# A change to a kernel

A Trainium2 kernel in raw Bass. Each change is traced through the code before it is run; then its result is given, and at the end why.

## The inputs

The reference program's inputs, by name, type and shape:

~~~text
L0_attn_hidden_state: float32 [8, 256, 128]
L0_attn_attention_mask: int32 [4, 256]
L0_attn_w_q: float32 [128, 128]
L0_attn_w_k: float32 [128, 128]
L0_attn_w_v: float32 [128, 128]
L0_attn_w_o: float32 [128, 128]
L0_ffn_ln1_g: float32 [128]
L0_ffn_ln1_b: float32 [128]
L0_ffn_attn_w: float32 [128, 128]
L0_ffn_ln2_g: float32 [128]
L0_ffn_ln2_b: float32 [128]
L0_ffn_gate_w: float32 [8, 128]
L0_ffn_gate_proj: float32 [8, 512, 128]
L0_ffn_up_proj: float32 [8, 512, 128]
L0_ffn_down_proj: float32 [8, 128, 512]
~~~

## The kernel

This version passes the check below. Parts that the changes do not touch are left out, as marked.

~~~python
from contextlib import ExitStack
import concourse.bass as bass
from concourse import mybir
P = 128
F32 = mybir.dt.float32
BF16 = mybir.dt.bfloat16
U32 = mybir.dt.uint32
I32 = mybir.dt.int32
ALU = mybir.AluOpType
ACT = mybir.ActivationFunctionType
AX = mybir.AxisListType
EPS = 1e-5
HEADS = 16
HD = 8
# ... lines 15 to 17 left out
EXPERTS = 8
TOP = 2
LAG = 2
RING = 4
ROW = 132
C_IDENT, C_UPPER, C_ONES, C_IOTA, C_REGION, C_DEST = 0, 128, 256, 384, 400, 416
C_LOWER, C_STEP, C_TILE, C_PAD, C_SHARE, C_END = 424, 488, 504, 544, 676, 684
class Batch:
    def __init__(self, n, parity, pair):
        self.n, self.parity, self.pair = n, parity, pair
    def plus(self, d):
        p = self.parity + d
        return Batch(self.n + d, p % 2, self.pair + p // 2)
def fixed(n):
    return Batch(n, n % 2, n // 2)
class Tile:
    def __init__(self, n, slot, round_):
        self.n, self.slot, self.parity, self.round = n, slot, slot % 2, round_
    def plus(self, d):
        s = self.slot + d
        return Tile(self.n + d, s % RING, self.round + s // RING)
def fixed_tile(n):
    return Tile(n, n % RING, n // RING)
def block_kernel(nc, x, wqk, wv, wo, attn_w, gate_w, norms, gate_up, down, consts, out):
    NB, S, D = x.shape
    QT = S // P
    NT = NB * QT
    TOKENS = NB * S
    INTER = down.shape[1] // EXPERTS
    IC = INTER // P
    REGION = TOKENS + P
# ... lines 49 to 54 left out
    xs = nc.dram_tensor("routed_rows", [EXPERTS * REGION + P, ROW], F32, kind="Internal").ap()
# ... lines 56 to 58 left out
    with ctx:
        def sb(name, shape, dt=F32):
            return ctx.enter_context(nc.sbuf_tensor(name, shape, dt))
        def bank(name):
            return ctx.enter_context(nc.psum_tensor(name, [P, 512], F32))
        def sem(name):
            return ctx.enter_context(nc.semaphore(name))
        cst = sb("cst", [P, C_END])
        ident = cst[:, C_IDENT:C_IDENT + P]
        iota8 = cst[:, C_IOTA:C_IOTA + 16].rearrange("p (t e) -> p t e", e=EXPERTS)
        region_base = cst[:, C_REGION:C_REGION + 16]
        ident_b = sb("ident_b", [P, P], BF16)
# ... lines 71 to 76 stand in the diff
        wqk_sb = sb("wqk_sb", [P, 2, P])
        wv_sb = sb("wv_sb", [P, P])
        wo_sb = sb("wo_sb", [P, P])
        attn_w_sb = sb("attn_w_sb", [P, P])
        gate_w_sb = sb("gate_w_sb", [P, EXPERTS])
        norms_sb = sb("norms_sb", [P, 4])
        x_sb = sb("x_sb", [P, NT, D])
        x2_sb = sb("x2_sb", [P, NT, D])
        h_sb = sb("h_sb", [P, NT, D])
        x_st = sb("x_st", [P, NT, 6])
        x_mv = sb("x_mv", [P, NT, 2])
        x_ve = sb("x_ve", [P, NT])
# ... lines 89 to 94 left out
        stacks = sb("stacks", [P, 2, 2, HEADS, S], BF16)
        q_stack, k_stack = stacks[:, 0], stacks[:, 1]
# ... lines 97 to 99 left out
        v_aug = sb("v_aug", [P, 2, QT, HEADS, 32])
# ... lines 101 to 125 left out
        rows = sb("rows", [P, 2, QT, TOP, ROW])
# ... lines 127 to 130 left out
        chosen = sb("chosen", [P, TOP, QT, EXPERTS])
        chosen_b = sb("chosen_b", [P, 2, QT, EXPERTS], BF16)
        in_batch = sb("in_batch", [P, EXPERTS], BF16)
        before = sb("before", [P, 2, EXPERTS], BF16)
        gap = sb("gap", [P, QT])
        gap_e = sb("gap_e", [P, QT])
# ... lines 137 to 143 stand in the diff
        n_tiles = sb("n_tiles", [P, EXPERTS])
        tile_lo = sb("tile_lo", [P, EXPERTS, EXPERTS])
        tile_end = sb("tile_end", [P, EXPERTS])
# ... lines 147 to 155 left out
        rows_in = sb("rows_in", [P, RING, ROW])
        w_now = sb("w_now", [P, 2, 2 * INTER])
        rT = sb("rT", [P, 2, P])
        silu = sb("silu", [P, 2, INTER])
        hidT = sb("hidT", [P, 2, INTER])
# ... lines 161 to 175 stand in the diff
        s_cst, s_wqk, s_wvo, s_wffn = sem("consts_in"), sem("wqk_in"), sem("small_weights_in"), sem("ffn_weights_in")
# ... lines 177 to 182 stand in the diff
        s_parts = [sem("parts_in_dram_0"), sem("parts_in_dram_1")]
        s_stack = [[sem(f"stack_in_{p}{f}") for f in range(2)] for p in range(2)]
        s_v_ps, s_v = sem("v_in_psum"), sem("v_in_sbuf")
        s_smax_ps, s_smax = sem("max_scores_in_psum"), sem("max_found")
        s_sh_hi, s_sh, s_shT_ps, s_shT = sem("shift_high"), sem("shift_low"), sem("shiftT_in_psum"), sem("shiftT_in_sbuf")
        s_shin = [sem("shift_rows_in_0"), sem("shift_rows_in_1")]
        s_sexp_ps, s_exp, s_pv = sem("exp_scores_in_psum"), sem("probs_ready"), sem("pv_group_done")
        s_u = sem("pv_bank_copied")
        s_uT, s_den, s_ctx = sem("ctx_tile_in_psum"), sem("denominators_inverted"), sem("ctx_tile_ready")
        s_ctxT_ps, s_ctxT, s_y_ps, s_y = sem("ctxT_in_psum"), sem("ctxT_in_sbuf"), sem("y_in_psum"), sem("y_in_sbuf")
        s_yst, s_ymv, s_yve, s_yr, s_yn, s_x2 = sem("y_stats"), sem("y_mean_var"), sem("y_var_eps"), sem("y_rstd"), sem("y_normed"), sem("x2_ready")
        s_zst, s_zmv, s_zve, s_zr, s_z, s_zn = sem("x2_stats"), sem("x2_mean_var"), sem("x2_var_eps"), sem("x2_rstd"), sem("z_ready"), sem("z_normed")
        s_znT_ps, s_znT, s_aw_ps, s_h = sem("znT_in_psum"), sem("znT_in_sbuf"), sem("attn_w_in_psum"), sem("h_ready")
        s_hst, s_hmv, s_hve, s_hr, s_hn = sem("h_stats"), sem("h_mean_var"), sem("h_var_eps"), sem("h_rstd"), sem("h_normed")
        s_tT_ps, s_tT, s_lg_ps, s_lg = sem("tT_in_psum"), sem("tT_in_sbuf"), sem("logits_in_psum"), sem("logits_in_sbuf")
        s_top, s_idx, s_oh, s_chb, s_inb, s_bef = sem("top_values"), sem("top_indices"), sem("one_hots"), sem("chosen_bf16"), sem("batch_counted"), sem("counts_before")
        s_gap, s_gape, s_gaps, s_w0, s_w1 = sem("logit_gap"), sem("gap_exp"), sem("gap_sum"), sem("weight_0"), sem("weight_1")
        s_pl_ps, s_pl, s_slot = sem("places_in_psum"), sem("chosen_places_in_sbuf"), sem("slots_ready")
        s_hn2, s_dst = sem("rows_copied"), sem("destinations_written")
        s_scat = [sem("rows_scattered_0"), sem("rows_scattered_1")]
        s_cnt_ps, s_tab = sem("counts_in_psum"), sem("table_step")
        s_pad = sem("padding_written")
        s_rin = [sem(f"rows_in_{i}") for i in range(RING)]
        s_wn, s_rT_ps, s_rT = sem("expert_weights_placed"), sem("rowsT_in_psum"), sem("rowsT_in_sbuf")
# ... lines 207 to 216 stand in the diff
        def tile_at(b, t):
            return at(b.n * QT + t)
        def scattered(b):
            return SCATTER * (b.pair + 1) + 16 * b.parity
        def wait(eng, s, value, own=False):
            if not isinstance(value, int) or value > 0:
                eng.wait_ge(s, value)
                if own and not isinstance(value, int):
                    eng.nop(nofuse=True)
        def pipeline(eng, step):
            step(fixed(-1), a=True, m=True, e=False, c=False, d=False, first=True)
            step(fixed(0), a=True, m=True, e=True, c=False, d=False)
# ... lines 229 to 234 left out
            step(fixed(NB), a=False, m=False, e=False, c=True, d=True)
            step(fixed(NB + 1), a=False, m=False, e=False, c=False, d=True)
        def max_turn(s, m, e, h):
            if h < LAG:
                return (s, HEADS - LAG + h) if e else None
            return (s.plus(1), h - LAG) if m else None
        def tiles(eng, body):
            for n in range(RING):
                body(fixed_tile(n), first=n == 0)
            with eng.Fori(1, TILES // RING - 1) as i:
                for slot in range(RING):
                    body(Tile(i * RING + slot, slot, i))
# ... lines 247 to 257 stand in the diff
        def _(sp):
            sp.dma_start(x_sb[:, 0:QT, :], x[0].rearrange("(t p) d -> p t d", p=P)).then_inc(s_xin[0], 16)
            sp.dma_start(cst[:, :], consts).then_inc(s_cst, 16)
            sp.dma_start(wqk_sb[:, :, :], wqk).then_inc(s_wqk, 16)
            sp.dma_start(x_sb[:, QT:2 * QT, :], x[1].rearrange("(t p) d -> p t d", p=P)).then_inc(s_xin[1], 16)
            sp.dma_start(wv_sb[:, :], wv).then_inc(s_wvo, 16)
            sp.dma_start(wo_sb[:, :], wo).then_inc(s_wvo, 16)
            sp.dma_start(attn_w_sb[:, :], attn_w).then_inc(s_wvo, 16)
            sp.dma_start(gate_w_sb[:, :], gate_w).then_inc(s_wvo, 16)
            sp.dma_start(norms_sb[:, :], norms).then_inc(s_wvo, 16)
            sp.dma_start(x_sb[:, 2 * QT:NT, :], x[2:NB].rearrange("b (t p) d -> p (b t) d", p=P)).then_inc(s_xin[2], 16)
            def send_parts(b):
                wait(sp, s_lo, b.n + 1, own=True)
                for f in range(2):
                    sp.dma_start(parts_dram[b.parity, f].rearrange("w i c t -> c (w i) t"),
                                 parts[64 * f:64 * f + 64, b.parity].rearrange("c w i t -> c (w i) t")).then_inc(s_parts[f], 16)
            def stack(b, f, between=lambda: None):
                wait(sp, s_parts[f], 16 * (b.n + 1), own=True)
                wait(sp, s_sexp_ps, (b.n - 2) * HEADS + HD * f + HD, own=True)
                k_parts = parts_dram[b.parity, f, 1].rearrange("i (d s) t -> (i d) (s t)", s=HD)
                sp.dma_start(k_stack[0:STACK, b.parity, HD * f:HD * f + HD, :],
                             k_parts.unsqueeze(0).to_broadcast([PARTS, PARTS * HD, HD * S])).then_inc(s_stack[b.parity][f], 16)
                for i in range(PARTS):
                    if i == 1:
                        between()
                    q_part = parts_dram[b.parity, f, 0, i].rearrange("(d s) t -> d (s t)", s=HD)
                    sp.dma_start(q_stack[24 * i:24 * i + 24, b.parity, HD * f:HD * f + HD, :],
                                 q_part.unsqueeze(0).to_broadcast([PARTS, HD, HD * S])).then_inc(s_stack[b.parity][f], 16)
            def shift_rows(b, f):
                wait(sp, s_shT, 2 * b.n + f + 1, own=True)
                sp.dma_start(q_stack[STACK:STACK + SHIFT_ROWS, b.parity, HD * f:HD * f + HD, :], shiftT[:, f, :]
# ... lines 289 to 297 stand in the diff
                    send_parts(s.plus(2))
                    stack(s.plus(2), 0, between=lambda: shift_rows(s.plus(1), 0))
                elif m:
# ... lines 301 to 320 stand in the diff
                wait(sp, s_aux, t.n - RING + 1, own=True)
                sp.dma_start(rows_in[:, t.slot, :], xs[bass.ds(row, P), :]).then_inc(s_rin[t.slot], 16)
            tiles(sp, load_rows)
            for s_ in s_ysc:
# ... lines 325 to 346 stand in the diff
                pe.wait_ge(s_sh, 2 * b.n + f + 1)
                before_this()
                for t in range(QT):
# ... lines 350 to 352 left out
            def x_T(b, before_this):
                wait(pe, s_xn, QT * b.n + QT)
                before_this()
                for t in range(QT):
                    last = nc.tensor.transpose(ps_a[:, t * P:t * P + P], xn[:, t, :], ident)
                last.then_inc(s_xnT_ps, 1)
            def project_qk(b):
                wait(pe, s_xnT, b.n + 1)
                for w in range(2):
                    last = nc.tensor.matmul(ps_a[:, w * S:w * S + S], wqk_sb[:, w, :], xnT[:, b.parity, :], start=True, stop=True)
                last.then_inc(s_qk_ps, 1)
# ... lines 364 to 430 left out
            def step(s, a, m, e, c, d, first=False):
                A, M, C, D_ = s.plus(2), s.plus(1), s.plus(-1), s.plus(-2)
                nothing = lambda: None
# ... lines 434 to 439 stand in the diff
                        max_scores(*turn)
                    if e:
                        exp_scores(s, h)
                    if h == 0 and c:
                        pv(C, 3)
                    if h == 2 and c:
# ... lines 446 to 453 stand in the diff
                        if not m:
                            wait(pe, s_pl, D_.n)
                        zn_T(D_)
                    if h == 4 and c:
                        wait(pe, s_ctx, 2 * C.n + 1)
# ... lines 459 to 467 stand in the diff
                    if h == 6 and c:
                        ctx_T(C)
                    if h == 8 and c:
                        two_tiles(C, ps_c, s_ctxT, C.n + 1, ctxT, wo_sb[:, :], P, s_y_ps)
                    if h == 9 and m:
                        project_v(M, (lambda: wait(pe, s_rest, A.n + 1)) if a else (lambda: wait(pe, s_shT, 2 * s.n + 2)))
# ... lines 474 to 477 left out
                    if h == 11 and m:
                        shift_T(M, 0, lambda: wait(pe, s_v, M.n + 1))
# ... lines 480 to 486 left out
            pe.wait_ge(s_cst, 16)
            pe.wait_ge(s_const_b, 3)
            pe.wait_ge(s_wqk, 16)
            pe.wait_ge(s_wvo, 16 * 5)
# ... lines 491 to 533 left out
        def _(act):
            def x_T(b):
                wait(act, s_xnT_ps, b.n + 1)
                nc.scalar.copy(xnT[:, b.parity, :], ps_a[:, 0:S]).then_inc(s_xnT, 1)
            def high_part(b):
                wait(act, s_qk_ps, b.n + 1)
                nc.scalar.copy(parts[:, b.parity, :, 0, :], ps_a[:, :].rearrange("p (w t) -> p w t", w=2)).then_inc(s_hi, 1)
            def middle_part(b):
                wait(act, s_rest, b.n + 1)
                nc.scalar.copy(parts[:, b.parity, :, 1, :], rest1[:, :, :]).then_inc(s_mid, 1)
            def normed(src, dst, r, nb, done):
                for t in range(QT):
                    nc.scalar.activation(dst(t), src(t), ACT.Identity, bias=nb(t), scale=r(t)).then_inc(done, 1)
            def x_normed(b):
                wait(act, s_xnow, b.n + 1)
                wait(act, s_xnT_ps, b.n)
                now = x_now[:, b.parity]
                normed(lambda t: x_sb[:, tile_at(b, t), :], lambda t: xn[:, t, :],
                       lambda t: now[:, 0, t:t + 1], lambda t: now[:, 1, t:t + 1], s_xn)
# ... lines 553 to 568 left out
            def exps(b, h):
# ... lines 570 to 572 left out
                act.wait_ge(s_sexp_ps, b.n * HEADS + h + 1)
# ... lines 574 to 590 left out
            def gap_exp(b):
                wait(act, s_gap, b.n + 1)
                nc.scalar.activation(gap_e[:, :], gap[:, :], ACT.Exp).then_inc(s_gape, 1)
            def step(s, a, m, e, c, d, first=False):
                A, M, C, D_ = s.plus(2), s.plus(1), s.plus(-1), s.plus(-2)
# ... lines 596 to 621 stand in the diff
                    if h == 8 and c:
                        y_out(C)
                    if h == 9 and m:
                        v_out(M)
                    if h == 9 and d:
                        affine(D_, s_tT_ps, tT[:, :], s_tT, 2)
                    if h == 10 and e:
                        pv_out(s, 0)
                    if h == 11 and c:
# ... lines 631 to 638 stand in the diff
                wait(act, s_up, t.n - 1)
                nc.scalar.activation(rT[:, t.parity, :], ps_rT[t.parity][:, 0:P], ACT.Identity, bias=norms_sb[:, 3:4],
                                     scale=norms_sb[:, 2:3]).then_inc(s_rT, 1)
            def silu_of(t, first=False, last=False):
                if first:
                    row_T(t)
                if not last:
                    row_T(t.plus(1))
                wait(act, s_gate, t.n + 1)
# ... lines 648 to 653 stand in the diff
                for t in range(QT):
                    nc.vector.bn_stats(st[:, t, :], src(t)).then_inc(s_st, 1)
                wait(dve, s_st, 2 * b.n + 2, own=True)
                for t in range(QT):
                    nc.vector.bn_aggr(mv[:, t, :], st[:, t, :]).then_inc(s_mv, 1)
            def x_stats(first, last):
                for t in range(first, last):
                    nc.vector.bn_stats(x_st[:, t, :], x_sb[:, t, :]).then_inc(s_xst, 1)
                dve.wait_ge(s_xst, last)
                for t in range(first, last):
                    nc.vector.bn_aggr(x_mv[:, t, :], x_st[:, t, :]).then_inc(s_xmv, 1)
            def x_scales(b):
                dve.wait_ge(s_xnb, min(b.n + 1, 3) if isinstance(b.n, int) else 3)
                nc.vector.tensor_copy(x_now[:, b.parity], x_rn[:, :, tiles_of(b)]).then_inc(s_xnow, 1)
            def zn_of(b):
                wait(dve, s_zr, b.n + 1)
                for t in range(QT):
                    nc.vector.tensor_scalar(zn[:, t, :], x2_sb[:, tile_at(b, t), :], z_mv[:, t, 0:1], z_r[:, 1, t:t + 1],
                                            ALU.subtract, ALU.mult).then_inc(s_zn, 1)
            def rest_of(b):
                wait(dve, s_hi, b.n + 1)
                wait(dve, s_lo, b.n)
                nc.vector.tensor_tensor(rest1[:, :, :], ps_a[:, :].rearrange("p (w t) -> p w t", w=2), parts[:, b.parity, :, 0, :],
                                        ALU.subtract).then_inc(s_rest, 1)
# ... lines 678 to 723 left out
            def both_choices(b):
                wait(dve, s_oh, b.n + 1)
                nc.vector.tensor_tensor(chosen_b[:, b.parity], chosen[:, 0], chosen[:, 1], ALU.add).then_inc(s_chb, 1)
            def slots_and_counts(b):
                wait(dve, s_pl_ps, b.n + 1)
                nc.vector.tensor_tensor(place_c[:, :, :], chosen[:, :, :, :].rearrange("p c t e -> p c (t e)"),
                                        ps_d[:, 0:16].unsqueeze(1).to_broadcast([P, TOP, 16]), ALU.mult).then_inc(s_pl, 1)
                wait(dve, s_chb, b.n + 1)
                nc.vector.tensor_tensor(in_batch[:, :], chosen_b[:, b.parity, 0, :], chosen_b[:, b.parity, 1, :], ALU.add).then_inc(s_inb, 1)
                wait(dve, s_pl, b.n + 1)
                with nc.allow_low_precision(reason="the sum is a whole number below 2 ** 24"):
                    nc.vector.tensor_reduce(slot[:, b.parity, :], place_c[:, :, :].rearrange("p c (t e) -> p (c t) e", e=EXPERTS),
                                            AX.X, ALU.add).then_inc(s_slot, 1)
                wait(dve, s_inb, b.n + 1)
                nc.vector.tensor_tensor(before[:, 1 - b.parity, :], before[:, b.parity, :], in_batch[:, :], ALU.add).then_inc(s_bef, 1)
            def step(s, a, m, e, c, d, first=False):
                A, M, C, D_ = s.plus(2), s.plus(1), s.plus(-1), s.plus(-2)
                if first:
# ... lines 742 to 747 stand in the diff
                    if h == 0 and a and not first:
                        x_scales(A)
                    turn = max_turn(s, m, e, h)
# ... lines 751 to 763 left out
                        ctx_tile(C, 1)
                    if h == 4 and d:
                        wait(dve, s_z, 2 * D_.n + 2)
# ... lines 767 to 773 stand in the diff
                    if h == 9 and c:
                        wait(dve, s_y, C.n + 1, own=True)
                        stats(C, lambda t: y_sb[:, t, :], y_st, y_mv, s_yst, s_ymv)
                    if h == 10 and m:
                        shift_low(M, 0)
                    if h == 11 and d:
                        logits_out(D_)
                    if h == 11 and m:
                        shift_out(M, 0)
# ... lines 783 to 788 left out
                    if h == 13 and c:
                        wait(dve, s_x2, C.n + 1, own=True)
                        stats(C, lambda t: x2_sb[:, tile_at(C, t), :], z_st, z_mv, s_zst, s_zmv)
                    if h == 15 and d:
                        slots_and_counts(D_)
            dve.wait_ge(s_cst, 16)
            nc.vector.tensor_copy(ident_b[:, :], ident).then_inc(s_const_b, 1)
            nc.vector.tensor_copy(upper_b[:, :], cst[:, C_UPPER:C_UPPER + P]).then_inc(s_const_b, 1)
            nc.vector.tensor_copy(ones_b[:, :], cst[:, C_ONES:C_ONES + P]).then_inc(s_const_b, 1)
            nc.vector.tensor_copy(before[:, 0, :], cst[:, C_SHARE:C_END]).then_inc(s_bef, 1)
            dve.wait_ge(s_bef, 1)
# ... lines 800 to 805 stand in the diff
                steps[0] += 1
                instruction.then_inc(s_tab, 1)
                dve.wait_ge(s_tab, steps[0])
            def row_of(column, n):
                return cst[:, column:column + n]
            tri = row_of(C_LOWER, EXPERTS * EXPERTS).rearrange("p (a b) -> p a b", b=EXPERTS)
            dve.wait_ge(s_cnt_ps, 1)
            link(nc.vector.tensor_tensor(cnt[:, :], ps_c[:, 0:EXPERTS], region_base[:, 0:EXPERTS], ALU.subtract))
            link(nc.vector.tensor_tensor(tile_gt[:, :, :], cnt[:, :].unsqueeze(2).to_broadcast([P, EXPERTS, 16]),
                                         row_of(C_STEP, 16).unsqueeze(1).to_broadcast([P, EXPERTS, 16]), ALU.is_gt))
            link(nc.vector.tensor_reduce(n_tiles[:, :], tile_gt[:, :, :], AX.X, ALU.add))
# ... lines 817 to 839 left out
            def hidden(t):
# ... lines 841 to 844 left out
                nc.vector.tensor_tensor(hidT[:, p, :], ps_up[p][:, :], silu[:, p, :], ALU.mult).then_inc(s_hid, 1)
            def result(t):
# ... lines 847 to 849 left out
                nc.vector.tensor_scalar(res[:, p, :], ps_res[t.parity][:, 0:P], weight[:, p:p + 1], None, ALU.mult).then_inc(s_res, 1)
            def place_weights(t):
                col = dve.value_load(table[0:1, 1, at(t.n)], min_val=0, max_val=(EXPERTS - 1) * 2 * INTER)
                wait(dve, s_up, t.n - 1)
                nc.vector.tensor_copy(w_now[:, t.parity, :], gate_up_sb[:, bass.ds(col, 2 * INTER)]).then_inc(s_wn, 1)
            def tile_elementwise(t, first=False, last=False):
                if first:
                    place_weights(t)
                if not last:
                    place_weights(t.plus(1))
                aux(t)
                hidden(t)
                if not first:
                    result(t.plus(-1))
# ... lines 864 to 887 stand in the diff
                wait(pool, s_mv, 2 * b.n + 2, own=True)
                nc.gpsimd.tensor_scalar(ve[:, :], mv[:, :, 1], EPS, None, ALU.add).then_inc(s_ve, 1)
                nc.gpsimd.tensor_scalar(nm[:, :], mv[:, :, 0], -1.0, None, ALU.mult).then_inc(s_ve, 1)
                wait(pool, s_ve, 2 * b.n + 2, own=True)
                nc.gpsimd.tensor_tensor(r[:, :], ve[:, :], neg_half[:, 0:QT], ALU.pow).then_inc(s_r, 1)
                wait(pool, s_r, b.n + 1, own=True)
                nc.gpsimd.tensor_tensor(nb[:, :], nm[:, :], r[:, :], ALU.mult).then_inc(s_nb, 1)
            def low_part(b):
                wait(pool, s_mid, b.n + 1, own=True)
                nc.gpsimd.tensor_tensor(parts[:, b.parity, :, 2, :], rest1[:, :, :], parts[:, b.parity, :, 1, :],
                                        ALU.subtract).then_inc(s_lo, 1)
            def x_rstd(first, last, count):
                pool.wait_ge(s_xmv, last)
                nc.gpsimd.tensor_scalar(x_ve[:, first:last], x_mv[:, first:last, 1], EPS, None, ALU.add).then_inc(s_xve, 1)
                nc.gpsimd.tensor_scalar(neg_mean[:, first:last], x_mv[:, first:last, 0], -1.0, None, ALU.mult).then_inc(s_xve, 1)
                pool.wait_ge(s_xve, 2 * count)
                nc.gpsimd.tensor_tensor(x_rn[:, 0, first:last], x_ve[:, first:last], neg_half[:, 0:last - first], ALU.pow).then_inc(s_xr, 1)
                pool.wait_ge(s_xr, count)
                nc.gpsimd.tensor_tensor(x_rn[:, 1, first:last], neg_mean[:, first:last], x_rn[:, 0, first:last],
                                        ALU.mult).then_inc(s_xnb, 1)
            def x2(b):
                wait(pool, s_yn, 2 * b.n + 2, own=True)
                nc.gpsimd.tensor_tensor(x2_sb[:, tiles_of(b), :], yn[:, :, :], x_sb[:, tiles_of(b), :], ALU.add).then_inc(s_x2, 1)
# ... lines 911 to 920 left out
            def copy_rows(b):
                wait(pool, s_hn, 2 * b.n + 2, own=True)
                nc.gpsimd.tensor_scalar(rows[:, b.parity, :, 1, 0:P], rows[:, b.parity, :, 0, 0:P], 1.0, 0.0, ALU.mult, ALU.add).then_inc(s_hn2, 1)
                at = rows[:, b.parity, :, :, P + 1]
                nc.gpsimd.tensor_scalar(at, at, float(2 * S), None, ALU.add).then_inc(s_dst, 1)
            def weights(b):
                wait(pool, s_gape, b.n + 1, own=True)
                nc.gpsimd.tensor_scalar(gap_s[:, :], gap_e[:, :], 1.0, None, ALU.add).then_inc(s_gaps, 1)
                wait(pool, s_gaps, b.n + 1, own=True)
                nc.gpsimd.tensor_tensor(rows[:, b.parity, :, 0, P], gap_s[:, :], neg_one[:, :], ALU.pow).then_inc(s_w0, 1)
                wait(pool, s_w0, b.n + 1, own=True)
                nc.gpsimd.tensor_tensor(rows[:, b.parity, :, 1, P], gap_e[:, :], rows[:, b.parity, :, 0, P], ALU.mult).then_inc(s_w1, 1)
            def scatter(b):
                wait(pool, s_hn2, b.n + 1, own=True)
                wait(pool, s_dst, b.n + 1, own=True)
                wait(pool, s_w1, b.n + 1, own=True)
                wait(pool, s_slot, b.n + 1, own=True)
                for k in range(TOP):
                    for t in range(QT):
                        j = k * QT + t
                        nc.gpsimd.indirect_dma_start(
                            out=xs[:, :], out_offset=bass.IndirectOffsetOnAxis(ap=slot[:, b.parity, j:j + 1], axis=0),
                            in_=rows[:, b.parity, t, k, :], in_offset=None,
                            bounds_check=EXPERTS * REGION - 1, oob_is_err=False).then_inc(s_scat[b.parity], 16)
            def step(s, a, m, e, c, d, first=False):
# ... lines 946 to 958 stand in the diff
                if c:
                    rstd(C, y_mv, y_ve, neg_mean_y, y_r, y_nb, s_ymv, s_yve, s_yr, s_ynb)
                    x2(C)
                    z_rstd(C)
# ... lines 963 to 985 stand in the diff
                p = t.slot
                wait(pool, s_res, t.n + 1, own=True)
                nc.gpsimd.indirect_dma_start(
                    out=ys[:, :], out_offset=bass.IndirectOffsetOnAxis(ap=dest[:, p:p + 1], axis=0),
                    in_=res[:, p, :], in_offset=None,
                    bounds_check=TOP * TOKENS - 1, oob_is_err=False).then_inc(s_ysc[p], 16)
            def tile_moves(t, first=False, last=False):
                if not first:
                    scatter_results(t.plus(-1))
# ... lines 995 to 1010 stand in the diff
    c[:, C_UPPER:C_UPPER + P] = np.triu(np.ones((P, P)), 1)
    c[:, C_ONES:C_ONES + P] = 1.0
    c[:, C_IOTA:C_IOTA + 16] = np.tile(np.arange(EXPERTS), 2)
    c[:, C_REGION:C_REGION + 16] = np.tile(np.arange(EXPERTS) * region, 2)
    for parity in range(2):
        for t in range(2):
            for k in range(TOP):
                c[:, C_DEST + parity * 4 + t * 2 + k] = k * tokens + (parity - 2) * batch + t * P + np.arange(P)
    c[:, C_LOWER:C_LOWER + 64] = np.tril(np.ones((EXPERTS, EXPERTS))).reshape(-1)
    c[:, C_STEP:C_STEP + 16] = np.arange(16) * P
    c[:, C_TILE:C_TILE + C_PAD - C_TILE] = np.arange(C_PAD - C_TILE)
# ... lines 1022 to 1024 left out
def layouts(np, v):
# ... lines 1026 to 1031 left out
    gate_up = np.stack([gate, up], axis=2).reshape(d, -1)
    down = v["L0_ffn_down_proj"].transpose(0, 2, 1)
    down = down.reshape(EXPERTS, -1, P, d).transpose(2, 0, 1, 3).reshape(P, -1)
# ... lines 1035 to 1056 left out
~~~

## The check

Each version is built for the chip and then run in the instruction-level simulator with its race detector on. The run must end, and the outputs must be finite and agree with the reference within bounds. A version can fail by a data race, a semaphore race, a deadlock, NaN or inf, wrong values, a read of memory that it has not written, or a refusal by the build. The simulator fills memory that was never written with NaN and refuses most reads of bytes that still belong to an earlier tile.

## Change 1, to the kernel above

~~~diff
--- before.py
+++ after.py
@@ -71,6 +71,7 @@
         upper_b = sb("upper_b", [P, P], BF16)
         ones_b = sb("ones_b", [P, P], BF16)
         neg_half = sb("neg_half", [P, NT])
+        table_loaded = sb("table_loaded", [P, 1])
         neg_one = sb("neg_one", [P, QT])
         neg_mean = sb("neg_mean", [P, NT])
         neg_mean_y, neg_mean_z, neg_mean_h = sb("neg_mean_y", [P, QT]), sb("neg_mean_z", [P, QT]), sb("neg_mean_h", [P, QT])
@@ -137,7 +138,7 @@
         gap_s = sb("gap_s", [P, QT])
         place_c = sb("place_c", [P, TOP, 16])
         slot = sb("slot", [P, 2, TOP * QT], U32)
-        gate_up_sb = stacks[:, :, :, :, :].rearrange("p w a h s -> p (w a h s)").bitcast(F32)
+        gate_up_sb = sb("gate_up_sb", [P, EXPERTS * 2 * INTER])
         down_sb = sb("down_sb", [P, EXPERTS * INTER])
         cnt = sb("cnt", [P, EXPERTS])
         tile_gt = sb("tile_gt", [P, EXPERTS, 16])
@@ -161,15 +162,16 @@
         dest = sb("dest", [P, RING], U32)
         weight = sb("weight", [P, RING])
         res = sb("res", [P, RING, D])
-        ya = sb("ya", [P, 2, TOP, QT, D])
-        o1 = sb("o1", [P, 2, QT, D])
-        o2 = sb("o2", [P, 2, QT, D])
-        o_st = sb("o_st", [P, 2, QT, 6])
-        o_mv = sb("o_mv", [P, 2, QT, 2])
-        o_ve = sb("o_ve", [P, 2, QT])
-        o_r = sb("o_r", [P, 2, QT])
-        on = sb("on", [P, 2, QT, D])
-        x3 = sb("x3", [P, 2, QT, D])
+        room = stacks[:, :, :, :, :].rearrange("p w a h s -> p (w a h s)").bitcast(F32)
+        ya = room[:, 0:TOP * NT * D].rearrange("p (c t d) -> p c t d", c=TOP, d=D)
+        o1 = on = room[:, TOP * NT * D:(TOP + 1) * NT * D].rearrange("p (t d) -> p t d", d=D)
+        o2 = x3 = room[:, (TOP + 1) * NT * D:(TOP + 2) * NT * D].rearrange("p (t d) -> p t d", d=D)
+        o_st = sb("o_st", [P, RING, QT, 6])
+        o_mv = sb("o_mv", [P, RING, QT, 2])
+        o_ve = sb("o_ve", [P, RING, QT])
+        neg_mean_o = sb("neg_mean_o", [P, RING, QT])
+        o_r = sb("o_r", [P, RING, QT])
+        o_nb = sb("o_nb", [P, RING, QT])
         ps = [bank(f"ps{i}") for i in range(8)]
         ps_max, ps_exp, ps_pv, ps_a, ps_c, ps_d = ps[0:2], ps[2:4], ps[4], ps[5], ps[6], ps[7]
         ps_gate, ps_up, ps_rT, ps_res = ps[0:2], ps[2:4], ps[4:6], ps[6:8]
@@ -177,6 +179,7 @@
         s_xin = [sem("x_in_0"), sem("x_in_1"), sem("x_in_rest")]
         s_const_b, s_stack_ones, s_vzero, s_rows0 = sem("bf16_consts"), sem("stack_ones"), sem("v_ones"), sem("rows_cleared")
         s_xst, s_xmv, s_xve, s_xr = sem("x_stats"), sem("x_mean_var"), sem("x_var_eps"), sem("x_rstd")
+        s_half = sem("exponents_ready")
         s_xnb, s_xnow, s_ynb, s_znb, s_hnb = sem("x_bias"), sem("x_scales_at_hand"), sem("y_bias"), sem("z_bias"), sem("h_bias")
         s_xn, s_xnT_ps, s_xnT = sem("x_normed"), sem("xT_in_psum"), sem("xT_in_sbuf")
         s_qk_ps, s_hi, s_rest, s_mid, s_lo = sem("qk_in_psum"), sem("high_part"), sem("rest_after_high"), sem("middle_part"), sem("low_part")
@@ -207,10 +210,10 @@
         s_gate, s_up, s_silu, s_hid = sem("gate_in_psum"), sem("up_in_psum"), sem("silu_ready"), sem("hidden_ready")
         s_res_ps, s_aux, s_res = sem("result_in_psum"), sem("weight_and_destination"), sem("result_ready")
         s_ysc = [sem(f"results_scattered_{i}") for i in range(RING)]
-        s_ya = [sem("results_in_0"), sem("results_in_1")]
+        s_ya = [sem(f"results_in_{i}") for i in range(RING)]
         s_o1, s_o2, s_ost, s_omv, s_ove, s_or, s_on, s_x3 = (sem("h_plus_first"), sem("ffn_out"), sem("ffn_stats"), sem("ffn_mean_var"),
                                                             sem("ffn_var_eps"), sem("ffn_rstd"), sem("ffn_normed"), sem("x3_ready"))
-        s_out = [sem("out_written_0"), sem("out_written_1")]
+        s_onb, s_out = sem("ffn_bias"), sem("out_written")
         block = ctx.enter_context(nc.Block())
         def tiles_of(b):
             return at(b.n * QT, QT)
@@ -247,11 +250,9 @@
             for n in range(TILES - RING, TILES):
                 body(fixed_tile(n), last=n == TILES - 1)
         def batches(eng, body):
-            body(fixed(0))
-            body(fixed(1))
-            with eng.Fori(1, NB // 2) as i:
-                body(Batch(i * 2, 0, i))
-                body(Batch(i * 2 + 1, 1, i))
+            with eng.Fori(0, NB // RING) as i:
+                for slot in range(RING):
+                    body(Tile(i * RING + slot, slot, i))
         def at(n, k=1):
             return slice(n, n + k) if isinstance(n, int) else bass.ds(n, k)
         @block.sync
@@ -289,9 +290,13 @@
                              ).then_inc(s_shin[f], 16)
             def step(s, a, m, e, c, d, first=False):
                 if first:
-                    send_parts(s.plus(1))
-                    stack(s.plus(1), 0)
-                    stack(s.plus(1), 1)
+                    for b in (s.plus(1), s.plus(2)):
+                        send_parts(b)
+                        stack(b, 0)
+                        stack(b, 1)
+                    sp.dma_start(down_sb[:, :], down).then_inc(s_wffn, 16)
+                    shift_rows(s.plus(1), 0)
+                    return
                 if e:
                     shift_rows(s, 1)
                 if a:
@@ -301,20 +306,16 @@
                     shift_rows(s.plus(1), 0)
                 if a:
                     stack(s.plus(2), 1)
-                if first:
-                    sp.dma_start(down_sb[:, :], down).then_inc(s_wffn, 16)
-                if not m and e:
-                    sp.wait_ge(s_sexp_ps, NB * HEADS)
-                    sp.dma_start(gate_up_sb, gate_up).then_inc(s_wffn, 16)
-            sp.wait_ge(s_stack_ones, 3)
+            sp.dma_start(gate_up_sb[:, :], gate_up).then_inc(s_wffn, 16)
+            sp.wait_ge(s_stack_ones, 2)
             pipeline(sp, step)
             sp.wait_ge(s_tab, TABLE_STEPS)
-            for p in range(2):
-                sp.wait_ge(s_scat[p], scattered(fixed(NB - 2 + p)))
             for e_ in range(EXPERTS):
                 row = sp.value_load(pad_at[0:1, e_:e_ + 1], min_val=0, max_val=EXPERTS * REGION - P)
                 sp.dma_start(xs[bass.ds(row, P), :], cst[:, C_PAD:C_PAD + ROW]).then_inc(s_pad, 16)
             sp.wait_ge(s_pad, 16 * EXPERTS)
+            for p in range(2):
+                sp.wait_ge(s_scat[p], scattered(fixed(NB - 2 + p)))
             def load_rows(t, first=False, last=False):
                 row = sp.value_load(table[0:1, 0, at(t.n)], min_val=0, max_val=EXPERTS * REGION)
                 wait(sp, s_rT_ps, t.n - RING + 1, own=True)
@@ -325,22 +326,20 @@
                 sp.wait_ge(s_, TILES // RING * 16)
             ys_v = ys.rearrange("(c b t p) d -> b p c t d", c=TOP, t=QT, p=P)
             out_v = out.rearrange("b (t p) d -> b p t d", p=P)
-            def load(n, p):
+            def load(b):
                 for c in range(TOP):
-                    sp.dma_start(ya[:, p, c, :, :], ys_v[at(n), :, c, :, :].rearrange("b p t d -> (b p) t d")).then_inc(s_ya[p], 16)
+                    sp.dma_start(ya[:, c, tiles_of(b), :], ys_v[at(b.n), :, c, :, :].rearrange("b p t d -> (b p) t d")
+                                 ).then_inc(s_ya[b.slot], 16)
             def store(b):
                 wait(sp, s_x3, b.n + 1, own=True)
-                sp.dma_start(out_v[at(b.n)].rearrange("b p t d -> (b p) t d"), x3[:, b.parity]).then_inc(s_out[b.parity], 16)
-            load(0, 0)
-            load(1, 1)
-            with sp.Fori(0, NB // 2 - 1) as i:
-                for p in range(2):
-                    store(Batch(i * 2 + p, p, i))
-                    load(i * 2 + (p + 2), p)
-            store(fixed(NB - 2))
-            store(fixed(NB - 1))
-            for p in range(2):
-                sp.wait_ge(s_out[p], 16 * (NB // 2))
+                sp.dma_start(out_v[at(b.n)].rearrange("b p t d -> (b p) t d"), x3[:, tiles_of(b), :]).then_inc(s_out, 16)
+            for n in range(RING):
+                load(fixed_tile(n))
+            for n in range(RING, NB):
+                sp.wait_ge(s_onb, n - RING + 1)
+                load(fixed_tile(n))
+            batches(sp, store)
+            sp.wait_ge(s_out, 16 * NB)
         @block.tensor
         def _(pe):
             def shift_T(b, f, before_this):
@@ -434,6 +433,8 @@
                 if first:
                     x_T(M, nothing)
                     project_qk(M)
+                    x_T(A, lambda: wait(pe, s_rest, M.n + 1))
+                    project_qk(A)
                 for h in range(HEADS):
                     turn = max_turn(s, m, e, h)
                     if turn:
@@ -446,8 +447,8 @@
                         wait(pe, s_y, C.n)
                         wait(pe, s_u, 2 * C.n + 2)
                         ctx_tile(C, 0)
-                    if h == 2 and a:
-                        x_T(A, (lambda: wait(pe, s_shT, 2 * s.n + 1)) if e else (lambda: wait(pe, s_rest, M.n + 1)))
+                    if h == 2 and a and e:
+                        x_T(A, lambda: wait(pe, s_shT, 2 * s.n + 1))
                     if h == 3 and e:
                         shift_T(s, 1, (lambda: wait(pe, s_xnT, A.n + 1)) if a else (lambda: wait(pe, s_shT, 2 * s.n + 1)))
                     if h == 2 and d:
@@ -459,9 +460,8 @@
                         ctx_tile(C, 1)
                     if h == 4 and d:
                         two_tiles(D_, ps_d, s_znT, D_.n + 1, znT, attn_w_sb[:, :], P, s_aw_ps)
-                    if h == 5 and a:
-                        if e:
-                            wait(pe, s_shT, 2 * s.n + 2)
+                    if h == 5 and a and e:
+                        wait(pe, s_shT, 2 * s.n + 2)
                         project_qk(A)
                     if h == 5 and e:
                         pv(s, 0)
@@ -596,26 +596,32 @@
                 if first:
                     x_normed(M)
                     x_T(M)
+                    x_normed(A)
                     high_part(M)
                     middle_part(M)
+                    x_T(A)
+                    high_part(A)
+                    middle_part(A)
+                    act.wait_ge(s_vzero, 2)
+                    act.wait_ge(s_wvo, 16 * 5)
                 for h in range(HEADS):
                     if e:
                         exps(s, h)
-                    if h == 0 and a:
+                    if h == 0 and a and e:
                         x_normed(A)
                     if h == 1 and c:
                         pv_out(C, 1)
-                    if h == 2 and a:
+                    if h == 2 and a and e:
                         x_T(A)
                     if h == 2 and d:
                         affine(D_, s_znT_ps, znT[:, :], s_znT, 0)
                     if h == 3 and d:
                         z_of(D_)
-                    if h == 5 and a:
+                    if h == 5 and a and e:
                         high_part(A)
                     if h == 6 and c:
                         ctx_T(C)
-                    if h == 7 and a:
+                    if h == 7 and a and e:
                         middle_part(A)
                     if h == 7 and d:
                         h_normed(D_)
@@ -631,8 +637,8 @@
                         y_normed(C)
                     if h == 14 and d:
                         gap_exp(D_)
-            act.wait_ge(s_vzero, 2)
-            act.wait_ge(s_wvo, 16 * 5)
+            act.wait_ge(s_half, 1)
+            nc.scalar.activation(table_loaded[:, :], neg_half[:, 0:1], ACT.Exp)
             pipeline(act, step)
             def row_T(t):
                 wait(act, s_rT_ps, t.n + 1)
@@ -648,6 +654,11 @@
                 wait(act, s_hid, t.n - 1)
                 nc.scalar.activation(silu[:, t.parity, :], ps_gate[t.parity][:, :], ACT.Silu).then_inc(s_silu, 1)
             tiles(act, silu_of)
+            def normed_o(b):
+                wait(act, s_onb, b.n + 1)
+                normed(lambda t: o2[:, tile_at(b, t), :], lambda t: on[:, tile_at(b, t), :],
+                       lambda t: o_r[:, b.slot, t:t + 1], lambda t: o_nb[:, b.slot, t:t + 1], s_on)
+            batches(act, normed_o)
         @block.vector
         def _(dve):
             def stats(b, src, st, mv, s_st, s_mv):
@@ -742,6 +753,7 @@
                     x_scales(M)
                     x_scales(A)
                     rest_of(M)
+                    rest_of(A)
                     dve.wait_ge(s_xin[2], 16)
                     x_stats(2 * QT, NT)
                 for h in range(HEADS):
@@ -767,7 +779,7 @@
                         h_out(D_)
                     if h == 5 and d:
                         stats(D_, lambda t: h_sb[:, tile_at(D_, t), :], h_st, h_mv, s_hst, s_hmv)
-                    if h == 6 and a:
+                    if h == 6 and a and e:
                         rest_of(A)
                     if h == 9 and m:
                         shift_high(M, 0)
@@ -800,6 +812,7 @@
             for b in range(2):
                 dve.wait_ge(s_xin[b], 16)
                 x_stats(b * QT, b * QT + QT)
+            nc.vector.memset(k_stack, 1.0).then_inc(s_stack_ones, 1)
             pipeline(dve, step)
             steps = [0]
             def link(instruction):
@@ -864,24 +877,19 @@
                 if last:
                     result(t)
             tiles(dve, tile_elementwise)
-            def add_and_norm(b):
-                n, p = b.n, b.parity
-                dve.wait_ge(s_ya[p], b.pair * 32 + 32)
-                nc.vector.tensor_tensor(o1[:, p], ya[:, p, 0], h_sb[:, tiles_of(b), :], ALU.add).then_inc(s_o1, 1)
+            def add(b):
+                n = b.n
+                dve.wait_ge(s_ya[b.slot], b.round * 32 + 32)
+                nc.vector.tensor_tensor(o1[:, tiles_of(b), :], ya[:, 0, tiles_of(b), :], h_sb[:, tiles_of(b), :], ALU.add).then_inc(s_o1, 1)
                 wait(dve, s_o1, n + 1)
-                nc.vector.tensor_tensor(o2[:, p], ya[:, p, 1], o1[:, p], ALU.add).then_inc(s_o2, 1)
+                nc.vector.tensor_tensor(o2[:, tiles_of(b), :], ya[:, 1, tiles_of(b), :], o1[:, tiles_of(b), :], ALU.add).then_inc(s_o2, 1)
                 wait(dve, s_o2, n + 1, own=True)
                 for t in range(QT):
-                    nc.vector.bn_stats(o_st[:, p, t, :], o2[:, p, t, :]).then_inc(s_ost, 1)
+                    nc.vector.bn_stats(o_st[:, b.slot, t, :], o2[:, tile_at(b, t), :]).then_inc(s_ost, 1)
                 wait(dve, s_ost, n * 2 + 2, own=True)
                 for t in range(QT):
-                    nc.vector.bn_aggr(o_mv[:, p, t, :], o_st[:, p, t, :]).then_inc(s_omv, 1)
-                wait(dve, s_x3, n - 1)
-                wait(dve, s_or, n + 1)
-                for t in range(QT):
-                    nc.vector.tensor_scalar(on[:, p, t, :], o2[:, p, t, :], o_mv[:, p, t, 0:1], o_r[:, p, t:t + 1],
-                                            ALU.subtract, ALU.mult).then_inc(s_on, 1)
-            batches(dve, add_and_norm)
+                    nc.vector.bn_aggr(o_mv[:, b.slot, t, :], o_st[:, b.slot, t, :]).then_inc(s_omv, 1)
+            batches(dve, add)
         @block.gpsimd
         def _(pool):
             def rstd(b, mv, ve, nm, r, nb, s_mv, s_ve, s_r, s_nb):
@@ -946,13 +954,25 @@
                 C, D_ = s.plus(-1), s.plus(-2)
                 if first:
                     low_part(s.plus(1))
+                    low_part(s.plus(2))
+                    nc.gpsimd.memset(neg_one[:, :], -1.0)
+                    nc.gpsimd.memset(v_aug[:, :, :, :, :], 0.0).then_inc(s_vzero, 1)
+                    pool.wait_ge(s_vzero, 1)
+                    nc.gpsimd.memset(v_aug[:, :, :, :, HD:HD + 1], 1.0).then_inc(s_vzero, 1)
+                    nc.gpsimd.memset(rows[:, :, :, :, :], 0.0).then_inc(s_rows0, 1)
+                    pool.wait_ge(s_rows0, 1)
+                    pool.wait_ge(s_cst, 16)
+                    nc.gpsimd.tensor_copy(rows[:, :, :, :, P + 1], cst[:, C_DEST:C_DEST + 8].rearrange("p (a t c) -> p a t c", a=2, t=QT)
+                                          ).then_inc(s_rows0, 1)
+                    pool.wait_ge(s_rows0, 2)
+                    nc.gpsimd.dma_start(xs[EXPERTS * REGION:EXPERTS * REGION + P, :], cst[:, C_PAD:C_PAD + ROW]).then_inc(s_scat[1], 16)
                     x_rstd(2 * QT, NT, 3)
                 if d:
                     prev = D_.plus(-1)
                     if not isinstance(prev.n, int) or prev.n >= 0:
                         wait(pool, s_scat[prev.parity], scattered(prev), own=True)
                     rstd(D_, h_mv, h_ve, neg_mean_h, h_r, h_nb, s_hmv, s_hve, s_hr, s_hnb)
-                if a:
+                if a and e:
                     low_part(s.plus(2))
                 if d:
                     copy_rows(D_)
@@ -963,23 +983,11 @@
                 if d:
                     weights(D_)
                     scatter(D_)
-            nc.gpsimd.memset(neg_half[:, :], -0.5).then_inc(s_stack_ones, 1)
-            pool.wait_ge(s_stack_ones, 1)
+            nc.gpsimd.memset(neg_half[:, :], -0.5).then_inc(s_half, 1)
+            pool.wait_ge(s_half, 1)
             x_rstd(0, QT, 1)
             x_rstd(QT, 2 * QT, 2)
-            nc.gpsimd.memset(q_stack, 0.0).then_inc(s_stack_ones, 1)
-            nc.gpsimd.memset(k_stack, 1.0).then_inc(s_stack_ones, 1)
-            nc.gpsimd.memset(neg_one[:, :], -1.0)
-            nc.gpsimd.memset(v_aug[:, :, :, :, :], 0.0).then_inc(s_vzero, 1)
-            pool.wait_ge(s_vzero, 1)
-            nc.gpsimd.memset(v_aug[:, :, :, :, HD:HD + 1], 1.0).then_inc(s_vzero, 1)
-            nc.gpsimd.memset(rows[:, :, :, :, :], 0.0).then_inc(s_rows0, 1)
-            pool.wait_ge(s_rows0, 1)
-            pool.wait_ge(s_cst, 16)
-            nc.gpsimd.tensor_copy(rows[:, :, :, :, P + 1], cst[:, C_DEST:C_DEST + 8].rearrange("p (a t c) -> p a t c", a=2, t=QT)
-                                  ).then_inc(s_rows0, 1)
-            pool.wait_ge(s_rows0, 2)
-            nc.gpsimd.dma_start(xs[EXPERTS * REGION:EXPERTS * REGION + P, :], cst[:, C_PAD:C_PAD + ROW]).then_inc(s_scat[1], 16)
+            nc.gpsimd.memset(stacks[:, 0].rearrange("p a h s -> p (a h s)").bitcast(F32), 0.0).then_inc(s_stack_ones, 1)
             pipeline(pool, step)
             pool.wait_ge(s_tab, TABLE_STEPS)
             def scatter_results(t):
@@ -995,16 +1003,25 @@
                 if last:
                     scatter_results(t)
             tiles(pool, tile_moves)
-            def finish(b):
-                n, p = b.n, b.parity
+            def rstd_o(b):
+                n, p = b.n, b.slot
                 wait(pool, s_omv, n * 2 + 2, own=True)
                 nc.gpsimd.tensor_scalar(o_ve[:, p, :], o_mv[:, p, :, 1], EPS, None, ALU.add).then_inc(s_ove, 1)
-                wait(pool, s_ove, n + 1, own=True)
+                nc.gpsimd.tensor_scalar(neg_mean_o[:, p, :], o_mv[:, p, :, 0], -1.0, None, ALU.mult).then_inc(s_ove, 1)
+                wait(pool, s_ove, 2 * n + 2, own=True)
                 nc.gpsimd.tensor_tensor(o_r[:, p, :], o_ve[:, p, :], neg_half[:, 0:QT], ALU.pow).then_inc(s_or, 1)
-                wait(pool, s_on, n * 2 + 2, own=True)
-                wait(pool, s_out[p], b.pair * 16, own=True)
-                nc.gpsimd.tensor_tensor(x3[:, p], on[:, p], x2_sb[:, tiles_of(b), :], ALU.add).then_inc(s_x3, 1)
-            batches(pool, finish)
+                wait(pool, s_or, n + 1, own=True)
+                nc.gpsimd.tensor_tensor(o_nb[:, p, :], neg_mean_o[:, p, :], o_r[:, p, :], ALU.mult).then_inc(s_onb, 1)
+            def finish(b):
+                wait(pool, s_on, b.n * 2 + 2, own=True)
+                nc.gpsimd.tensor_tensor(x3[:, tiles_of(b), :], on[:, tiles_of(b), :], x2_sb[:, tiles_of(b), :], ALU.add).then_inc(s_x3, 1)
+            with pool.Fori(0, NB // RING) as i:
+                for first_ in range(0, RING, 2):
+                    pair = [Tile(i * RING + first_ + k, first_ + k, i) for k in range(2)]
+                    for b in pair:
+                        rstd_o(b)
+                    for b in pair:
+                        finish(b)
 def constants(np, tokens, batch, region):
     c = np.zeros((P, C_END), np.float32)
     c[:, C_IDENT:C_IDENT + P] = np.eye(P)
~~~

### Trace

1. Hunks in order.
- `table_loaded` [P,1] is added.
- `gate_up_sb` leaves `stacks` for its own buffer.
- `ya`, `o1`/`on` and `o2`/`x3` become views of `stacks`; `o_*` get RING slots; `neg_mean_o` and `o_nb` are new.
- Semaphores: `s_half` and `s_onb` are new, `s_ya` has four, `s_out` has one.
- `batches` loops by RING.
- SP: first step reordered, `gate_up` loaded early, `s_stack_ones` wait becomes 2, padding goes before the `s_scat` waits, and the final loads and stores are rewritten.
- PE, ACT, DVE, Pool: batch 1's projection moves to the front of the first step (`a and e` guards). ACT's waits and Pool's memsets move; `k_stack` is set on DVE.
- Final phase: DVE adds, Pool forms scale and bias, ACT normalises, Pool adds the residual.

2. Sizes. `C_STEP` has 16 entries of 128 tokens and `C_TILE` has 40 tiles, which fits TOKENS = 2048, NB = 8, NT = 16, S = 256. `stacks` holds 2·2·16·256 bf16 = 32768 bytes, so `room` has 8192 fp32. `ya` takes 2·16·128 = 4096, `on` ends at 6144, `x3` at 8192: an exact fit. The new `gate_up_sb` takes 32768 bytes and the removed buffers give back 12288. The total cannot be formed, since declarations are left out; the printed buffers stay near 150 KiB of about 208.

3. Early tensors. `neg_half` is memset with `.then_inc(s_half, 1)`. Pool waits for it before its `pow`, and ACT waits `s_half` 1 before reading it into `table_loaded`, which nobody reads. Pool zeroes `stacks[:, 0]` as 4096 fp32 while DVE sets `k_stack`, the other half. Each adds 1 to `s_stack_ones`, and SP waits for 2, the full sum, so neither increment alone can meet it. The stack DMAs come after that wait.

4. First step, s = -1, M = 0, A = 1. Does the new order close a cycle?
- PE `x_T(M)` needs `s_xn` 2; `project_qk(M)` needs `s_xnT` 1.
- ACT does `x_normed(M)`, `x_T(M)`, `x_normed(A)`; the last waits `s_xnT_ps` 1, so `xn` has been read.
- PE `x_T(A)` waits `s_xn` 4 and `s_rest` 1. `rest_of(M)` itself waits `s_hi` 1, so both readers of `ps_a` are finished.
- `project_qk(A)` waits `s_xnT` 2, after ACT's copy.
- DVE `rest_of(A)` waits `s_hi` 2 and `s_lo` 1. Pool's `low_part(0)` waits `s_mid` 1, so `rest1` has been read by both readers before it is rewritten.
- Pool's `low_part(1)` needs `s_mid` 2, which ACT reaches before its `s_vzero` wait.
There is no cycle.

5. Moved waits. `v_out` writes `v_aug` at h = 9, after ACT's `s_vzero` 2. Pool's `rows` clearing precedes its own `rstd(D_)`. The line that writes rows on ACT is left out, but it needs the h scales from that `rstd`. DVE `x_scales(2)` needs `s_xnb` 3, which Pool reaches after `low_part(1)` and `s_xmv` 16; DVE issues those statistics in its first step, before that wait. `project_v(M)` still finds `s_rest` 2. The `a and e` guards remove exactly the calls that the front of the first step now makes.

6. SP first step. For b = 1 the `s_sexp_ps` values are -8 and 0, so neither waits. `shift_rows(0, 0)` now follows `stack(1, 1)`; it needs `s_shT` 1, which DVE reaches after max scores on batch 0, already stacked. The counts on `s_stack` are unchanged. `s_wffn` still totals 32 but in the other issue order; its waiters are left out.

7. Padding before `s_scat`. Can a pad DMA collide with a scatter in flight? The pad rows come from the table after `s_tab`, hence after all counts. From the printed lines an expert's tokens occupy its region up to `cnt`, and the block of 128 pad rows should start there (the line forming `pad_at` is left out). REGION = 2048 + 128 keeps it within the expert. The bytes are then disjoint. The declared output of the scatter is `xs[:, :]`, however, so a detector that took the whole declared range would see an overlap across queues. The four scatters of one batch are already unordered with one another over that same declared range, and the Trainium skill says DMAs sharing an engine or queue are not ordered in completion; this points to actual rows counting. `load_rows` comes after both `s_pad` and `s_scat` waits, so reads are covered.

8. Aliasing of `stacks` in the last phase. SP loads `ya` only after every `s_ysc`. Those follow Pool's scatters, DVE's results and PE's expert matmuls, which follow all score matmuls on PE; matmuls complete in program order by the Trainium skill. DVE writes `o1` and `o2` after `s_ya`, so these are covered as well.

9. Last phase, batch 0. DVE waits `s_ya[0]` 32, both loads. `o1`, `o2`, statistics, then Pool waits `s_omv` 2, `s_ove` 2 (two increments per batch now), `s_or` 1, and raises `s_onb` to 1. ACT then reads `o2` and overwrites `o1` as `on`; `o1` was read before `s_o2`, which precedes the statistics. Pool waits `s_on` 2 before `x3` overwrites `o2`, so ACT and `bn_stats` are done. SP stores at `s_x3` 1.

10. Slot reuse, batch 4. Is `o_mv[:, 0]` rewritten while Pool reads it? `add(4)` waits `s_ya[0]` 64, and `load(4)` was issued after `s_onb` 1, after Pool's reads for batch 0; the same wait shows DVE passed its 32. `o_r` and `o_nb` slot 0 are rewritten by `rstd_o(4)`, after `finish(0)` waited `s_on` 2. Batch 7: `load(7)` waits `s_onb` 4, reached after `finish(0)` and `finish(1)`, which do not wait on stores. The final `s_out` wait is 128 = 16·8. No hang and no reuse race.

11. Operands. Pool touches SBUF only. The loop slices keep a size-1 axis on both sides in `normed_o`, and `bn_stats` on `tile_at` slices is the form used for `h_sb`. DVE's adds now have three register-offset operands beside a register wait; the Trainium skill does not say of a limit, and nothing printed sets one.

12. Weighing: no certain fault appears. The riskiest access is the padding write beside the last scatters, closed by distinct rows per region and by the `s_scat` waits before `load_rows`. Slot reuse is closed by `sp.wait_ge(s_onb, n - RING + 1)` and, for `o_r` and `o_nb`, by Pool's `s_on` wait in `finish`. The unformed space total and the detector's granularity on indirect writes remain as doubts. The forecast is a pass.

Verdict before the run: it passes the check (chance of passing: 72 in 100).

### Result

The version passed the check.

## Why change 1 passed

A near version failed with a semaphore race:

~~~text
SemaphoreRace: DVE (I-3577) increments semaphore 108:stack_ones from 1 to 2 and is not ordered after Activation (I-2687)'s wait for it >= 1, which can be met by Pool (I-5039) (incremented it to 1) and also by this update: on hardware the wait may pass after either.
~~~

From that version to this one:

~~~diff
--- before.py
+++ after.py
@@ -180,4 +180,5 @@
         s_const_b, s_stack_ones, s_vzero, s_rows0 = sem("bf16_consts"), sem("stack_ones"), sem("v_ones"), sem("rows_cleared")
         s_xst, s_xmv, s_xve, s_xr = sem("x_stats"), sem("x_mean_var"), sem("x_var_eps"), sem("x_rstd")
+        s_half = sem("exponents_ready")
         s_xnb, s_xnow, s_ynb, s_znb, s_hnb = sem("x_bias"), sem("x_scales_at_hand"), sem("y_bias"), sem("z_bias"), sem("h_bias")
         s_xn, s_xnT_ps, s_xnT = sem("x_normed"), sem("xT_in_psum"), sem("xT_in_sbuf")
@@ -307,5 +308,5 @@
                     stack(s.plus(2), 1)
             sp.dma_start(gate_up_sb[:, :], gate_up).then_inc(s_wffn, 16)
-            sp.wait_ge(s_stack_ones, 3)
+            sp.wait_ge(s_stack_ones, 2)
             pipeline(sp, step)
             sp.wait_ge(s_tab, TABLE_STEPS)
@@ -637,5 +638,5 @@
                     if h == 14 and d:
                         gap_exp(D_)
-            act.wait_ge(s_stack_ones, 1)
+            act.wait_ge(s_half, 1)
             nc.scalar.activation(table_loaded[:, :], neg_half[:, 0:1], ACT.Exp)
             pipeline(act, step)
@@ -983,6 +984,6 @@
                     weights(D_)
                     scatter(D_)
-            nc.gpsimd.memset(neg_half[:, :], -0.5).then_inc(s_stack_ones, 1)
-            pool.wait_ge(s_stack_ones, 1)
+            nc.gpsimd.memset(neg_half[:, :], -0.5).then_inc(s_half, 1)
+            pool.wait_ge(s_half, 1)
             x_rstd(0, QT, 1)
             x_rstd(QT, 2 * QT, 2)
~~~

The easiest place to break was the exponent buffer. ACT's new warm-up reads `neg_half[:, 0:1]`, which Pool's memset writes, and in the same change the `k_stack` memset moves from Pool to DVE. In this version `nc.gpsimd.memset(neg_half[:, :], -0.5).then_inc(s_half, 1)` is the only printed increment of `s_half`. So `act.wait_ge(s_half, 1)` and `pool.wait_ge(s_half, 1)` can be met only by that memset.

`s_stack_ones` keeps two writers, Pool's zero fill and DVE's ones. Its one printed wait is SP's, for 2, the full sum, so neither increment alone meets it.

The near version counted the memset on `s_stack_ones` too, and SP waited for 3. ACT's wait for 1 could then be met by Pool's memset or by DVE's unordered increment. The message says exactly this, naming DVE, Pool and ACT's wait. DVE's increment says nothing about `neg_half`. Pool's own wait for 1, before its `pow`, likely had the same weakness; the message does not name it.

Before the change the three printed increments of `s_stack_ones` all stood on Pool, with `pool.wait_ge(s_stack_ones, 1)` after the first, so DVE could not meet that wait. The deciding rule, that a wait must not be reachable by another unordered increment, comes from the message.

On a chip. No chip run of this version is shown, and a pass in the simulator leaves that open.

The trace in hindsight. The forecast was right. Step 3 decided it: `s_half` is raised by the memset before Pool's and ACT's reads, and `s_stack_ones` is awaited only at 2, its full sum. 

Step 12 ranked the padding write as the riskiest access; the near run broke at the semaphore that step 3 had closed. The pass settles, for the build and simulator only, the space total of step 2, the three register-offset operands of step 11 and the overlap of padding and scatters in step 7. Step 7 leaned on the left-out line that forms `pad_at` and on a guess about the detector. Step 5 leaned on a left-out rows write, and step 6 on the left-out `s_wffn` waiters.

To carry over. When a memset moves to another engine but keeps its semaphore, recheck every wait on that semaphore: a wait below the full sum, such as ACT's for 1, may now be met by the wrong engine's increment.
